# Rescheduling of the first expert-weight loads around the row scatter in the expert phase

A Trainium2 kernel in raw Bass, reviewed for correctness before it was run.

## The reference

~~~python
import numpy as np
import jax
import jax.numpy as jnp
def _softmax(x, axis=-1):
    return jax.nn.softmax(x, axis=axis)
def _gelu(x):
    return jax.nn.gelu(x, approximate=True)
def _silu(x):
    return jax.nn.silu(x)
def _sigmoid(x):
    return jax.nn.sigmoid(x)
def _layernorm(x, axis=-1, eps=1e-05):
    m = jnp.mean(x, axis=axis, keepdims=True)
    v = jnp.var(x, axis=axis, keepdims=True)
    return (x - m) / jnp.sqrt(v + eps)
def _scatter_add(tgt, idx, src, axis=0):
    return tgt.at[idx].add(src)
def _segment_sum(src, seg, n):
    return jax.ops.segment_sum(src, seg, n)
kernel_name = 'mk_seq_preln_d1_jaxref_r4_95ad8f'
def setup_inputs(seed: int=0):
    np.random.seed(seed)
    _w = jnp.asarray
    def _L0_attn_setup():
        import jax, jax.numpy as jnp
        import numpy as np
        B, T, D = (4, 512, 512)
        H = 8
        DK = D // H
        DV = D // H
        KCONV = 4
        L2_EPS = 1e-06
        RMS_EPS = 1e-05
        def short_conv_silu(x, w):
            t = x.shape[1]
            xp = jnp.pad(x, ((0, 0), (KCONV - 1, 0), (0, 0)))
            y = sum((xp[:, i:i + t, :] * w[:, i] for i in range(KCONV)))
            return jax.nn.silu(y)
        def l2norm(x):
            return x * jax.lax.rsqrt(jnp.sum(x * x, axis=-1, keepdims=True) + L2_EPS)
        def delta_rule(q, k, v, beta):
            q = q * q.shape[-1] ** (-0.5)
            qt = jnp.swapaxes(q, 0, 1)
            kt = jnp.swapaxes(k, 0, 1)
            vt = jnp.swapaxes(v, 0, 1)
            bt = jnp.swapaxes(beta, 0, 1)
            def step(S, inp):
                q_, k_, v_, b_ = inp
                u = b_[..., None] * (v_ - jnp.einsum('bhk,bhkv->bhv', k_, S))
                S = S + jnp.einsum('bhk,bhv->bhkv', k_, u)
                o = jnp.einsum('bhk,bhkv->bhv', q_, S)
                return (S, o)
            S0 = jnp.zeros((q.shape[0], q.shape[2], q.shape[3], v.shape[3]), q.dtype)
            _, o = jax.lax.scan(step, S0, (qt, kt, vt, bt))
            return jnp.swapaxes(o, 0, 1)
        key = jax.random.key(seed)
        ks = jax.random.split(key, 10)
        w = 0.02
        return {'hidden_states': jax.random.normal(ks[0], (B, T, D), jnp.float32), 'Wq': jax.random.normal(ks[1], (D, D), jnp.float32) * w, 'Wk': jax.random.normal(ks[2], (D, D), jnp.float32) * w, 'Wv': jax.random.normal(ks[3], (D, D), jnp.float32) * w, 'Wb': jax.random.normal(ks[4], (D, H), jnp.float32) * w, 'conv_q': jax.random.normal(ks[5], (D, KCONV), jnp.float32) * 0.3, 'conv_k': jax.random.normal(ks[6], (D, KCONV), jnp.float32) * 0.3, 'conv_v': jax.random.normal(ks[7], (D, KCONV), jnp.float32) * 0.3, 'norm_w': jnp.ones((DV,), jnp.float32), 'Wo': jax.random.normal(ks[8], (D, D), jnp.float32) * w}
    _L0_attn_in = _L0_attn_setup()
    def _L0_ffn_setup():
        import jax, jax.numpy as jnp
        import numpy as np
        H = 512
        I = 352
        E = 16
        G = 4
        TOPK_GROUP = 2
        K = 4
        SI = 2 * I
        SCALE = 1.0
        NORM = True
        B, S = (4, 128)
        def _swiglu(h):
            g, u = jnp.split(h, 2, axis=-1)
            return jax.nn.silu(g) * u
        def _combine_weights(xt, gate_w):
            T = xt.shape[0]
            scores = jax.nn.softmax(xt @ gate_w.T, axis=-1)
            group_scores = scores.reshape(T, G, E // G).max(axis=-1)
            _, gidx = jax.lax.top_k(group_scores, TOPK_GROUP)
            gmask = jnp.zeros((T, G), bool).at[jnp.arange(T)[:, None], gidx].set(True)
            emask = jnp.repeat(gmask, E // G, axis=1)
            masked = jnp.where(emask, scores, 0.0)
            w, eidx = jax.lax.top_k(masked, K)
            if NORM:
                w = w / (w.sum(-1, keepdims=True) + 1e-20)
            w = w * SCALE
            return jnp.zeros((T, E), xt.dtype).at[jnp.arange(T)[:, None], eidx].add(w)
        key = jax.random.key(seed)
        ks = jax.random.split(key, 6)
        sc = lambda fan_in: 1.0 / np.sqrt(fan_in)
        return {'x': jax.random.normal(ks[0], (B, S, H), jnp.float32), 'gate_w': jax.random.normal(ks[1], (E, H), jnp.float32) * sc(H), 'expert_up_w': jax.random.normal(ks[2], (E, 2 * I, H), jnp.float32) * sc(H), 'expert_down_w': jax.random.normal(ks[3], (E, H, I), jnp.float32) * sc(I), 'shared_up_w': jax.random.normal(ks[4], (2 * SI, H), jnp.float32) * sc(H), 'shared_down_w': jax.random.normal(ks[5], (H, SI), jnp.float32) * sc(SI)}
    _L0_ffn_in = _L0_ffn_setup()
    _d = {'L0_attn_hidden_states': _L0_attn_in['hidden_states'], 'L0_attn_Wq': _L0_attn_in['Wq'], 'L0_attn_Wk': _L0_attn_in['Wk'], 'L0_attn_Wv': _L0_attn_in['Wv'], 'L0_attn_Wb': _L0_attn_in['Wb'], 'L0_attn_conv_q': _L0_attn_in['conv_q'], 'L0_attn_conv_k': _L0_attn_in['conv_k'], 'L0_attn_conv_v': _L0_attn_in['conv_v'], 'L0_attn_norm_w': _L0_attn_in['norm_w'], 'L0_attn_Wo': _L0_attn_in['Wo'], 'L0_ffn_gate_w': _L0_ffn_in['gate_w'], 'L0_ffn_expert_up_w': _L0_ffn_in['expert_up_w'], 'L0_ffn_expert_down_w': _L0_ffn_in['expert_down_w'], 'L0_ffn_shared_up_w': _L0_ffn_in['shared_up_w'], 'L0_ffn_shared_down_w': _L0_ffn_in['shared_down_w']}
    _x0 = _d['L0_attn_hidden_states']
    _d['L0_attn_hidden_states'] = jax.random.normal(jax.random.fold_in(jax.random.key(seed), 1), (1, 2048, 512), dtype=_x0.dtype)
    del _x0
    return _d
def reference(L0_attn_hidden_states, L0_attn_Wq, L0_attn_Wk, L0_attn_Wv, L0_attn_Wb, L0_attn_conv_q, L0_attn_conv_k, L0_attn_conv_v, L0_attn_norm_w, L0_attn_Wo, L0_ffn_gate_w, L0_ffn_expert_up_w, L0_ffn_expert_down_w, L0_ffn_shared_up_w, L0_ffn_shared_down_w):
    def _L0_attn_ref(hidden_states, Wq, Wk, Wv, Wb, conv_q, conv_k, conv_v, norm_w, Wo):
        import jax, jax.numpy as jnp
        import numpy as np
        B, T, D = (4, 512, 512)
        H = 8
        DK = D // H
        DV = D // H
        KCONV = 4
        L2_EPS = 1e-06
        RMS_EPS = 1e-05
        def short_conv_silu(x, w):
            t = x.shape[1]
            xp = jnp.pad(x, ((0, 0), (KCONV - 1, 0), (0, 0)))
            y = sum((xp[:, i:i + t, :] * w[:, i] for i in range(KCONV)))
            return jax.nn.silu(y)
        def l2norm(x):
            return x * jax.lax.rsqrt(jnp.sum(x * x, axis=-1, keepdims=True) + L2_EPS)
        def delta_rule(q, k, v, beta):
            q = q * q.shape[-1] ** (-0.5)
            qt = jnp.swapaxes(q, 0, 1)
            kt = jnp.swapaxes(k, 0, 1)
            vt = jnp.swapaxes(v, 0, 1)
            bt = jnp.swapaxes(beta, 0, 1)
            def step(S, inp):
                q_, k_, v_, b_ = inp
                u = b_[..., None] * (v_ - jnp.einsum('bhk,bhkv->bhv', k_, S))
                S = S + jnp.einsum('bhk,bhv->bhkv', k_, u)
                o = jnp.einsum('bhk,bhkv->bhv', q_, S)
                return (S, o)
            S0 = jnp.zeros((q.shape[0], q.shape[2], q.shape[3], v.shape[3]), q.dtype)
            _, o = jax.lax.scan(step, S0, (qt, kt, vt, bt))
            return jnp.swapaxes(o, 0, 1)
        x = hidden_states
        q = short_conv_silu(x @ Wq, conv_q)
        k = short_conv_silu(x @ Wk, conv_k)
        v = short_conv_silu(x @ Wv, conv_v)
        b, t = (x.shape[0], x.shape[1])
        q = q.reshape(b, t, H, DK)
        k = k.reshape(b, t, H, DK)
        v = v.reshape(b, t, H, DV)
        q = l2norm(q)
        k = l2norm(k)
        beta = jax.nn.sigmoid(x @ Wb)
        o = delta_rule(q, k, v, beta)
        o = o * jax.lax.rsqrt(jnp.mean(o * o, axis=-1, keepdims=True) + RMS_EPS) * norm_w
        o = o.reshape(b, t, H * DV)
        return o @ Wo
    def _L0_ffn_ref(x, gate_w, expert_up_w, expert_down_w, shared_up_w, shared_down_w):
        import jax, jax.numpy as jnp
        import numpy as np
        H = 512
        I = 352
        E = 16
        G = 4
        TOPK_GROUP = 2
        K = 4
        SI = 2 * I
        SCALE = 1.0
        NORM = True
        B, S = (4, 128)
        def _swiglu(h):
            g, u = jnp.split(h, 2, axis=-1)
            return jax.nn.silu(g) * u
        def _combine_weights(xt, gate_w):
            T = xt.shape[0]
            scores = jax.nn.softmax(xt @ gate_w.T, axis=-1)
            group_scores = scores.reshape(T, G, E // G).max(axis=-1)
            _, gidx = jax.lax.top_k(group_scores, TOPK_GROUP)
            gmask = jnp.zeros((T, G), bool).at[jnp.arange(T)[:, None], gidx].set(True)
            emask = jnp.repeat(gmask, E // G, axis=1)
            masked = jnp.where(emask, scores, 0.0)
            w, eidx = jax.lax.top_k(masked, K)
            if NORM:
                w = w / (w.sum(-1, keepdims=True) + 1e-20)
            w = w * SCALE
            return jnp.zeros((T, E), xt.dtype).at[jnp.arange(T)[:, None], eidx].add(w)
        Bq, Sq, _ = x.shape
        xt = x.reshape(-1, H)
        cw = _combine_weights(xt, gate_w)
        out = jnp.zeros_like(xt)
        for e in range(E):
            a = _swiglu(xt @ expert_up_w[e].T)
            out = out + cw[:, e:e + 1] * (a @ expert_down_w[e].T)
        out = out + _swiglu(xt @ shared_up_w.T) @ shared_down_w.T
        return out.reshape(Bq, Sq, H)
    x = L0_attn_hidden_states
    x = x + _L0_attn_ref(_layernorm(x, axis=-1), L0_attn_Wq, L0_attn_Wk, L0_attn_Wv, L0_attn_Wb, L0_attn_conv_q, L0_attn_conv_k, L0_attn_conv_v, L0_attn_norm_w, L0_attn_Wo)
    x = x + _L0_ffn_ref(_layernorm(x, axis=-1), L0_ffn_gate_w, L0_ffn_expert_up_w, L0_ffn_expert_down_w, L0_ffn_shared_up_w, L0_ffn_shared_down_w)
    return x
_drawn_inputs = setup_inputs
def setup_inputs(seed=0):
    import zlib
    import numpy as np
    out = dict(_drawn_inputs(seed))
    spreads = {'L0_attn_norm_w': (1.0, 0.2)}
    factors = {}
    for name, (base, spread) in spreads.items():
        noise = np.random.default_rng([zlib.crc32(name.encode()), seed]).standard_normal(out[name].shape)
        drawn = base * np.exp(spread * noise) if base else spread * noise
        out[name] = jnp.asarray(drawn.astype(out[name].dtype))
    for name, factor in factors.items():
        out[name] = (out[name] * factor).astype(out[name].dtype)
    return out
~~~

## The kernel before

This version passed the check below.

Parts that the change does not touch are left out, as marked.

~~~python
from contextlib import ExitStack
import concourse.bass as bass
from concourse import mybir
F32 = mybir.dt.float32
I32 = mybir.dt.int32
ALU = mybir.AluOpType
ACT = mybir.ActivationFunctionType
AX = mybir.AxisListType
P = 128
T, D = 2048, 512
H, DH = 8, 64
NT = T // P
DC = D // P
HH = H // 2
TAPS = 4
HALO = TAPS - 1
E = 16
LN_EPS, L2_EPS, RMS_EPS = 1e-5, 1e-6, 1e-5
I = 352
IC = [P, P, I - 2 * P]
UPW = DC * 2 * I
DNW = len(IC) * D
def load_expert(eng, buf, up, down, loaded):
    eng.dma_start(buf[:, 0:UPW].rearrange("p (c n) -> p c n", c=DC),
                  up.rearrange("(c p) n -> p c n", p=P)).then_inc(loaded, 16)
# ... lines 26 to 28 left out
PAIRS = NT // 2
PW = 2 * P
C = 64
HB = C // 2
SLOTS = 6
FIRST, LAST = -8, NT + 3
KQ_RING, KT_RING, VH_RING, NP_RING, TT_RING, ACC_RING = 4, 7, 5, 6, 4, 6
FRONT_W = DC * D * 3 + 3 * DC * (HALO + PW) + 2 * D + 2 * DC * PW + ACC_RING * PW + DC * PW + 2 * HB * HB
SHARED_W = 2 * (UPW + DNW)
RW = D + E + 4
B = 32
BLOCKS = P // B
G, TOPG, K = 4, 2, 4
GN = 512
NG = T // GN
TPG = GN // P
UNITS = 2 * len(IC)
NMM = 2 * DC * UNITS + TPG * UNITS
EARLY_MM = NMM + 2 * DC
FILL_AT, FILL = (11, 3), 2
XG_AT = SHARED_W
SA_AT = XG_AT + 2 * DC * GN
SSG_AT = SA_AT + UNITS * GN
FRONT_W = max(FRONT_W, SSG_AT + 2 * GN)
# ... lines 53 to 64 left out
EARLY_UNITS = UNITS + 1
EARLY_TILES = TPG
# ... lines 67 to 140 left out
def attention(nc, es, x_d, wq_d, wk_d, wv_d, wb_d, cq_d, ck_d, cv_d, nw_d, wo_d, gw_d, wup_d, wdn_d, region, wsh,
              route, sh, lg, acc_d, x2n_d, xT_d, xs_d, out):
    def sb(name, shape, dt=F32):
        return es.enter_context(nc.sbuf_tensor(name, shape, dt))
    def sem(name):
        return es.enter_context(nc.semaphore(name))
    def dram(name, shape):
        return nc.dram_tensor(name, shape, F32, kind="Internal").ap()
# ... lines 149 to 167 left out
    LA = [carve(HB * HB) for _ in range(2)]
# ... lines 169 to 183 left out
    NP = [sb(f"NP{i}", [P, H * C]) for i in range(NP_RING)]
    TT = [sb(f"TT{i}", [P, H * C]) for i in range(TT_RING)]
    PT = [sb(f"PT{i}", [P, H * C]) for i in range(2)]
    LX, LT = route["keep"][:, 0:HB * HB], route["keep"][:, HB * HB:2 * HB * HB]
# ... lines 188 to 201 left out
    def bank(name, n=1):
        return es.enter_context(nc.psum_tensor(name, [P, n, D], F32))
# ... lines 204 to 224 left out
    EARLY = 9 * DC
    ROUTE_AT, ROUTE_PARTS = (NT - TPG + 2, 2), 5 + 2 * (NG - 1)
# ... lines 227 to 257 left out
    with nc.Block() as block:
        @block.sync
        def _(sp):
# ... lines 261 to 294 left out
            def load_shared_up(i):
                sp.dma_start(wsh[i][:, 0:UPW].rearrange("p (c n) -> p c n", c=DC),
                             wup_d[E + i].rearrange("(c p) n -> p c n", p=P)).then_inc(s_wup[i], 16)
            def load_shared_down(i):
                sp.dma_start(wsh[i][:, UPW:UPW + 2 * D].rearrange("p (c n) -> p c n", c=2),
                             wdn_d[E + i][0:2 * P, :].rearrange("(c p) n -> p c n", p=P)).then_inc(s_wdn, 16)
                sp.dma_start(wsh[i][0:IC[2], UPW + 2 * D:UPW + DNW], wdn_d[E + i][2 * P:I, :]).then_inc(s_wdn, 16)
            def load_group(gr):
                sp.wait_ge(s_xts, 16 * TPG * (gr + 1))
# ... lines 304 to 935 left out
        def _(dve):
# ... lines 937 to 1016 left out
            def seed(b, i):
                M = LA[b % 2]
# ... lines 1019 to 1047 left out
            Z_PARTS = ((0, 4, 0, 16), (4, 4, 4, 12), (8, 8, 8, 8))
            T_PARTS = ((0, 8, 8), (8, 4, 12), (12, 4, 16))
# ... lines 1050 to 1194 left out
                            shared_gated(n)
                    for j in range(EARLY_TILES):
                        if fill_slot(u, s) == event_slot(down_end(j)):
                            shared_sums(j)
                    part = SLOTS * (u - ROUTE_AT[0]) + s - ROUTE_AT[1]
                    if 0 <= part < ROUTE_PARTS:
                        route_local(part)
                    if u == -3 and s == 1:
                        dve.wait_ge(s_wo, 4 * 16)
                        for c in range(DC):
                            dve.tensor_scalar(wo[:, c, :], wo[:, c, :], nw[:, 0:1], None, ALU.mult).then_inc(s_wos, 1)
NE = E + 2
NQ = K * T // P + E - 1
assert NQ % 2 == 1
NS = 3
def routing(nc, es, counts, scratch, lg, xall, pos, qslot, qexp, tiles_to, s_pos, s_read, s_routed, route, s_xall):
    def sb(name, shape, dt=F32):
        return es.enter_context(nc.sbuf_tensor(name, shape, dt))
    used = [0]
    def part(*shape):
        size = 1
        for n in shape:
            size *= n
        ap = scratch[:, used[0]:used[0] + size]
        used[0] += size
        return ap.rearrange("p (a b) -> p a b", b=shape[1]) if len(shape) == 2 else ap
    sc, rank, sel, s_sel = route["sc"], route["rank"], route["sel"], route["s_sel"]
    both = part(2 * TPG * E * E)
    pa, pb = both[:, 0:TPG * E * E], both[:, TPG * E * E:]
    cmp_ = part(NT, E)
    before, ones = part(P), part(P)
    cnt, seg, inc = part(E, NT), part(E, NT), part(E, NT)
    nti = sb("nti", [P, E], I32)
    nt, one_e, tinc, posf = part(E), part(E), part(E), part(NT, E)
    pj, ids = part(NT, K), part(NT)
    idi = sb("idi", [P, NT], I32)
    qi, qc = sb("qi", [1, NQ]), both[0:1, 0:NQ * E].rearrange("p (q e) -> p q e", e=E)
    qf, q3 = sb("qf", [1, NQ]), sb("q3", [1, NQ])
    pre, tot = counts[:, 0:NT * E], counts[:, NT * E:2 * NT * E]
    s_d, s_k, s_cnt, s_id2 = (es.enter_context(nc.semaphore(n)) for n in (
        "route_chain", "route_consts", "counts_psum", "row_ids"))
    def route_act(act):
        act.wait_ge(route["s_z"], 2)
        z = route["z"][:, NT - TPG:NT, :]
        act.activation(z, z, ACT.Exp).then_inc(route["s_e"], 1)
    def route_pool(pool):
        pool.memset(before[:, :], 1.0).then_inc(s_k, 1)
        pool.memset(ones[:, :], 1.0).then_inc(s_k, 1)
        pool.iota(qi[:, :], pattern=[[1, NQ]], base=0, channel_multiplier=0,
                  allow_small_or_imprecise_dtypes=True).then_inc(s_k, 1)
        pool.iota(idi[:, :], pattern=[[-P, NT]], base=T, channel_multiplier=-1,
                  allow_small_or_imprecise_dtypes=True).then_inc(s_id2, 1)
        pool.wait_ge(s_k, 3)
        pool.affine_select(out=before[:, :], in_=before[:, :], compare_op=ALU.is_gt, fill=0.0,
                           base=0, pattern=[[1, P]], channel_multiplier=-1).then_inc(s_k, 1)
    def route_pe(pe):
        pe.wait_ge(s_k, 4)
        pe.wait_ge(s_sel, 2)
        flat = sel[:, :, :].rearrange("p t e -> p (t e)")
        pe.matmul(pre[:, :], before[:, :], flat, start=True, stop=True).then_inc(s_cnt, 1)
        pe.matmul(tot[:, :], ones[:, :], flat, start=True, stop=True).then_inc(s_cnt, 1)
    def route_dve(dve):
        n = [0]
        def mark(ins):
            ins.then_inc(s_d, 1)
            n[0] += 1
        def marked():
            if n[0]:
                dve.wait_ge(s_d, n[0])
        def link(ins):
            mark(ins)
            marked()
        for step in range(7):
            local_routing(dve, mark, marked, lg, route["z"], sc, rank, sel, route["mx"], route["sm"], route["gs"],
                          route["grank"], route["gsel"], route["tri"], pa, pb, route["s_z"], route["s_e"], s_sel,
                          NT - TPG, TPG, step)
        link(dve.memset(seg[:, :, :], 1.0))
        link(dve.memset(seg[:, :, 0:1], 0.0))
        link(dve.memset(one_e[:, :], 1.0))
        dve.wait_ge(s_cnt, 2)
        link(dve.tensor_copy(cnt[:, :, :], tot[:, :].rearrange("p (t e) -> p e t", e=E)))
        link(dve.tensor_tensor_scan(inc[:, :, :].rearrange("p e t -> p (e t)"),
                                    seg[:, :, :].rearrange("p e t -> p (e t)"),
                                    cnt[:, :, :].rearrange("p e t -> p (e t)"), 0.0, ALU.mult, ALU.add))
        link(dve.tensor_tensor(cnt[:, :, :], inc[:, :, :], cnt[:, :, :], ALU.subtract))
        link(dve.tensor_scalar(nti[:, :], inc[:, :, NT - 1], float(P - 1), None, ALU.add))
        link(dve.tensor_scalar(nti[:, :], nti[:, :], 7, None, ALU.logical_shift_right))
        link(dve.tensor_scalar(nt[:, :], nti[:, :], 1.0, None, ALU.max))
        link(dve.tensor_tensor_scan(tinc[:, :], one_e[:, :], nt[:, :], 0.0, ALU.mult, ALU.add))
        link(dve.tensor_copy(tiles_to[:, :], tinc[0:1, :]))
        link(dve.tensor_tensor(nt[:, :], tinc[:, :], nt[:, :], ALU.subtract))
        link(dve.scalar_tensor_tensor(out=cnt[:, :, :], in0=nt[:, :].unsqueeze(2).to_broadcast([P, E, NT]),
                                      scalar=float(P), in1=cnt[:, :, :], op0=ALU.mult, op1=ALU.add))
        dve.tensor_tensor(posf[:, :, :], pre[:, :].rearrange("p (t e) -> p t e", e=E),
                          cnt[:, :, :].rearrange("p e t -> p t e"), ALU.add).then_inc(s_read, 1)
        dve.wait_ge(s_read, 1)
        for j in range(K):
            link(dve.tensor_scalar(sel[:, :, :], rank[:, :, :], float(j), None, ALU.is_equal))
            link(dve.tensor_tensor(cmp_[:, :, :], sel[:, :, :], posf[:, :, :], ALU.mult))
            link(dve.tensor_reduce(pj[:, :, j], cmp_[:, :, :], AX.X, ALU.add))
        dve.wait_ge(s_id2, 1)
        link(dve.tensor_copy(ids[:, :], idi[:, :]))
        dve.wait_ge(s_xall, 16 * NG)
        dve.tensor_copy(xall[:, :, D:D + E], sc[:, :, :]).then_inc(s_pos, 1)
        dve.tensor_copy(xall[:, :, D + E:RW], ids[:, :].unsqueeze(2).to_broadcast([P, NT, RW - D - E])).then_inc(s_pos, 1)
        dve.tensor_copy(pos[:, :, :], pj[:, :, :]).then_inc(s_pos, 1)
        dve.wait_ge(s_k, 4)
        link(dve.tensor_tensor(qc[:, :, :], qi[:, :].unsqueeze(2).to_broadcast([1, NQ, E]),
                               tinc[0:1, :].unsqueeze(1).to_broadcast([1, NQ, E]), ALU.is_ge))
        link(dve.tensor_reduce(qf[:, :], qc[:, :, :], AX.X, ALU.add))
        link(dve.tensor_scalar(qf[:, :], qf[:, :], float(E - 1), None, ALU.min))
        link(dve.tensor_copy(qexp[:, :], qf[:, :]))
        link(dve.tensor_copy(q3[:, :], qf[:, :]))
        for m in range(NS, E, NS):
            link(dve.tensor_scalar(qc[:, :, 0], qf[:, :], float(m), -float(NS), ALU.is_ge, ALU.mult))
            link(dve.tensor_tensor(q3[:, :], q3[:, :], qc[:, :, 0], ALU.add))
        dve.tensor_copy(qslot[:, :], q3[:, :]).then_inc(s_routed, 1)
    return route_act, route_pool, route_pe, route_dve
def experts(nc, es, wup_d, wdn_d, xs_d, acc_d, x2n_d, xT_d, lg, pos, qslot, qexp, tiles_to, wsh, route, sh, out):
    N = GN
    COUNTS_AT = EARLY_UNITS + 2
    BY_POOL = range(EARLY_UNITS, 2 * UNITS)
    def sb(name, shape, dt=F32):
        return es.enter_context(nc.sbuf_tensor(name, shape, dt))
    def sem(name):
        return es.enter_context(nc.semaphore(name))
    w = sb("w", [P, NS, UPW + DNW])
    ident = sb("ident2", [P, P])
    acc = sb("acc_all", [P, NT - EARLY_TILES, D])
    xall = sb("xall", [P, NT, RW])
    ups = [sb(f"ups{i}", [P, N]) for i in range(2)]
    xg, sa, ssg = sh["xg"], sh["sa"], sh["ssg"]
    xs = [sb(f"xs{i}", [P, D]) for i in range(2)]
    xsT = [sb(f"xsT{i}", [P, DC, P]) for i in range(2)]
    g, a = sb("g", [P, I]), sb("a", [P, I])
    aT = sb("aT", [P, len(IC), P])
    y = [sb(f"y{i}", [P, D]) for i in range(2)]
    mt = [sb(f"mt{i}", [P, RW - D]) for i in range(2)]
    wq, ix = [sb(f"wq{i}", [P, 1]) for i in range(2)], [sb(f"ix{i}", [P, 1], I32) for i in range(2)]
    def bank(n):
        return es.enter_context(nc.psum_tensor(n, [P, N], F32))
    pG, pU = [bank(f"pG{i}") for i in range(2)], [bank(f"pU{i}") for i in range(2)]
    pD = [bank(f"pD{i}") for i in range(TPG)]
    pA, pYq = pD[1], pD[2]
    s_w, s_accl, s_id = sem("weights_loaded"), sem("acc_loaded"), sem("ident_ready")
    s_xall, s_ups = sem("x2n_loaded"), sem("up_copied")
    s_xgl, s_sgp, s_sup, s_ssg, s_sa, s_sdn, s_sacc = (sh[n] for n in (
        "xg_loaded", "gate_psum", "up_psum", "silu", "gated", "down_psum", "added"))
    s_scat = sem("rows_scattered")
    s_xl, s_ml = [sem(f"slots_loaded{i}") for i in range(2)], [sem(f"slot_meta{i}") for i in range(2)]
    s_add, s_ex, s_base = sem("rows_added"), sem("meta_taken"), sem("base_stored")
    s_xT, s_gp, s_g, s_up, s_a, s_aTp, s_aT, s_yp, s_y = (sem(n) for n in (
        "slotsT_ready", "gate_psum", "gate_silu", "up_psum", "gated_ready", "gatedT_psum",
        "gatedT_ready", "y_psum2", "y_ready"))
    SD = 3
    def wup(part, k):
        return wsh[part][:, 2 * I * k:2 * I * (k + 1)]
    def wdn(part, c):
        return wsh[part][:, UPW + D * c:UPW + D * (c + 1)]
    def sdown(j):
        return pD[1 + j % SD]
    def run_slots(eng, body):
        body(0, 0)
        body(1, 1)
        with eng.Fori(1, (NQ - 3) // 2) as pair:
            body(2 * pair, 0)
            body(2 * pair + 1, 1)
        body(NQ - 3, 0)
        body(NQ - 2, 1)
        body(NQ - 1, 0)
        body(NQ, 1)
    def first(q):
        return isinstance(q, int) and q == 0
    def last(q):
        return isinstance(q, int) and q >= NQ - 1
    def end(q):
        return isinstance(q, int) and q == NQ
    def wait_pos(eng, s, value):
        if not (isinstance(value, int) and value <= 0):
            eng.wait_ge(s, value)
    s_pos, s_read, s_routed = sem("pos_ready"), sem("counts_read"), sem("routed")
    route_act, route_pool, route_pe, route_dve = routing(nc, es, pD[0], w[:, 2], lg, xall, pos, qslot, qexp, tiles_to,
                                                         s_pos, s_read, s_routed, route, s_xall)
    with nc.Block() as block:
        @block.sync
        def _(sp):
            def load_group(gr):
                for i in range(TPG):
                    sp.dma_start(xg[gr % 2][:, :, P * i:P * i + P],
                                 xT_d[TPG * gr + i].rearrange("p (c n) -> p c n", c=DC)).then_inc(s_xgl[gr % 2], 16)
            xv = x2n_d.rearrange("(t p) d -> p t d", p=P)
            for gr in range(NG):
                sp.dma_start(xall[:, TPG * gr:TPG * gr + TPG, 0:D], xv[:, TPG * gr:TPG * gr + TPG, :]).then_inc(s_xall, 16)
                if gr == 2:
                    load_group(2)
            for gr in range(1, NG):
                i = TPG * (gr - 1)
                sp.dma_start(acc[:, i:i + TPG, :], acc_d.rearrange("(t p) d -> p t d", p=P)
                             [:, i + TPG:i + 2 * TPG, :]).then_inc(s_accl, 16)
                sp.wait_ge(s_accl, 16 * gr)
            for s in range(2):
                load_expert(sp, w[:, s], wup_d[s], wdn_d[s], s_w)
                sp.wait_ge(s_w, 48 * (s + 1))
            sp.wait_ge(s_sup, 2 * UNITS)
            load_group(3)
            sp.wait_ge(s_routed, 1)
            load_expert(sp, w[:, 2], wup_d[2], wdn_d[2], s_w)
            ov = out.rearrange("b (t p) d -> p (b t) d", p=P)
            for gr in range(1, NG):
                i = TPG * (gr - 1)
                sp.wait_ge(s_sacc, TPG * (gr + 1))
                sp.dma_start(ov[:, i + TPG:i + 2 * TPG, :], acc[:, i:i + TPG, :]).then_inc(s_base, 16)
            for s in range(NS, E):
                sp.wait_ge(s_w, 48 * s)
                done = sp.value_load(tiles_to[0:1, s - NS:s - NS + 1], min_val=1, max_val=NQ)
                sp.wait_ge(s_yp, done)
                sp.nop(nofuse=True)
                sp.wait_ge(s_id, 2)
                load_expert(sp, w[:, s % NS], wup_d[s], wdn_d[s], s_w)
            sp.wait_ge(s_base, 16 * (NG - 1))
            sp.wait_ge(s_add, 16 * NQ)
        @block.gpsimd
        def _(pool):
            route_pool(pool)
            pool.memset(ident[:, :], 0.0).then_inc(s_id, 1)
            pool.wait_ge(s_id, 1)
            pool.affine_select(out=ident[:, :], in_=ident[:, :], compare_op=ALU.not_equal, fill=1.0,
                               base=0, pattern=[[-1, P]], channel_multiplier=1).then_inc(s_id, 1)
            for n in BY_POOL:
                c, m = n % UNITS, IC[n % len(IC)]
                pool.wait_ge(s_ssg, n + 1)
                pool.wait_ge(s_ups, n + 1 - EARLY_UNITS)
                pool.tensor_tensor(sa[0:m, c, :], ssg[n % 2][0:m, :], ups[n % 2][0:m, :], ALU.mult).then_inc(s_sa, 1)
            pool.wait_ge(s_pos, 3)
            for i in range(NT):
                for j in range(K):
                    pool.indirect_dma_start(out=xs_d[:, :], out_offset=bass.IndirectOffsetOnAxis(
                        ap=pos[:, i, j:j + 1], axis=0), in_=xall[:, i, :], in_offset=None).then_inc(s_scat, 16)
            pool.wait_ge(s_base, 16 * (NG - 1))
            flat = out.rearrange("b t d -> (b t) d")
            def body(q, par):
                if first(q):
                    return
                pool.wait_ge(s_y, q)
                pool.wait_ge(s_ex, q)
                if not (isinstance(q, int) and q < 2):
                    pool.wait_ge(s_add, (q - 1) * 16)
                pool.nop(nofuse=True)
                pool.wait_ge(s_id, 2)
                pool.indirect_dma_start(out=flat, out_offset=bass.IndirectOffsetOnAxis(ap=ix[1 - par][:, 0:1], axis=0),
                                        in_=y[1 - par][:, :], in_offset=None, bounds_check=T - 1, oob_is_err=False,
                                        compute_op=ALU.add).then_inc(s_add, 16)
            run_slots(pool, body)
        @block.scalar
        def _(act):
            def silu(n):
                m = IC[n % len(IC)]
                act.wait_ge(s_sa, n - 1)
                act.wait_ge(s_sgp, n + 1)
                act.activation(ssg[n % 2][0:m, :], pG[n % 2][0:m, :], ACT.Silu).then_inc(s_ssg, 1)
            def up_copy(n):
                m = IC[n % len(IC)]
                act.wait_ge(s_sup, n + 1)
                act.activation(ups[n % 2][0:m, :], pU[n % 2][0:m, :], ACT.Copy).then_inc(s_ups, 1)
            xv = xs_d.rearrange("(q a i) c -> q i a c", a=BLOCKS, i=B)
            mv = xs_d.rearrange("(q p) c -> q p c", p=P)
            def load_rows(q, par):
                if not (isinstance(q, int) and q < 2):
                    act.wait_ge(s_xT, q - 1)
                for b in range(BLOCKS):
                    act.dma_start(xs[par][B * b:B * b + B, :].rearrange("p (a c) -> p a c", a=BLOCKS),
                                  xv[q][:, :, P * b:P * b + P]).then_inc(s_xl[par], 16)
            def load_meta(q, par):
                if not (isinstance(q, int) and q < 2):
                    act.wait_ge(s_ex, q - 1)
                act.dma_start(mt[par][:, :], mv[q][:, D:RW]).then_inc(s_ml[par], 16)
            def body(q, par):
                if first(q):
                    act.wait_ge(s_scat, 16 * NT * K)
                    load_rows(0, 0)
                    load_meta(0, 0)
                    load_rows(1, 1)
                if not (isinstance(q, int) and q >= NQ - 2):
                    load_rows(q + 2, par)
                if not last(q):
                    load_meta(q + 1, 1 - par)
                if not end(q):
                    act.wait_ge(s_gp, q + 1)
                    wait_pos(act, s_a, q)
                    act.activation(g[:, :], pG[0][:, 0:I], ACT.Silu).then_inc(s_g, 1)
                if not first(q):
                    act.wait_ge(s_aTp, q)
                    wait_pos(act, s_yp, q - 1)
                    act.activation(aT[:, 0:2, :], pA[:, 0:2 * P].rearrange("p (c n) -> p c n", c=2), ACT.Copy)\
                       .then_inc(s_aT, 1)
                    act.activation(aT[0:IC[2], 2, :], pA[0:IC[2], 2 * P:3 * P], ACT.Copy).then_inc(s_aT, 1)
                if not first(q):
                    act.wait_ge(s_yp, q)
                    act.wait_ge(s_ex, q)
                    if not (isinstance(q, int) and q < 3):
                        act.wait_ge(s_add, (q - 2) * 16)
                    act.activation(y[1 - par][:, :], pYq[:, :], ACT.Copy, scale=wq[1 - par][:, 0:1]).then_inc(s_y, 1)
            route_act(act)
            for n in range(EARLY_UNITS, NG * UNITS):
                silu(n)
                if n in BY_POOL:
                    up_copy(n)
            run_slots(act, body)
        @block.vector
        def _(dve):
            def gated(n):
                c, m = n % UNITS, IC[n % len(IC)]
                if c == 0:
                    dve.wait_ge(s_sdn, TPG * (n // UNITS))
                dve.wait_ge(s_ssg, n + 1)
                dve.wait_ge(s_sup, n + 1)
                dve.tensor_tensor(sa[0:m, c, :], ssg[n % 2][0:m, :], pU[n % 2][0:m, :], ALU.mult)\
                   .then_inc(s_sa, 1)
            def accumulate(j):
                dve.wait_ge(s_sdn, j + 1)
                dve.wait_ge(s_accl, 16 * (j // TPG))
                dve.tensor_tensor(acc[:, j - TPG, :], acc[:, j - TPG, :], sdown(j)[:, :], ALU.add).then_inc(s_sacc, 1)
            def turn_rows(q, par):
                dve.wait_ge(s_xl[par], (q - par) * 32 + 64)
                wait_pos(dve, s_up, q - 1)
                dve.transpose(xsT[par][:, :, :].rearrange("p k (a i) -> p a k i", a=BLOCKS),
                              xs[par][:, :].rearrange("p (a k j) -> p a k j", a=BLOCKS, k=DC)).then_inc(s_xT, 1)
            def take_meta(q, par):
                expert = dve.value_load(qexp[0:1, bass.ds(q, 1)], min_val=0, max_val=E - 1)
                dve.wait_ge(s_ml[par], (q - par) * 8 + 16)
                if not (isinstance(q, int) and q < 2):
                    dve.wait_ge(s_y, q - 1)
                    dve.wait_ge(s_add, (q - 1) * 16)
                dve.tensor_copy(wq[par][:, :], mt[par][:, bass.ds(expert, 1)])
                dve.tensor_scalar(ix[par][:, :], mt[par][:, E:E + 1], -1.0, float(T), ALU.mult, ALU.add).then_inc(s_ex, 1)
            def body(q, par):
                if first(q):
                    turn_rows(0, 0)
                if not last(q):
                    turn_rows(q + 1, 1 - par)
                if not end(q):
                    dve.wait_ge(s_g, q + 1)
                    dve.wait_ge(s_up, q + 1)
                    wait_pos(dve, s_aTp, q)
                    dve.tensor_tensor(a[:, :], g[:, :], pU[0][:, 0:I], ALU.mult).then_inc(s_a, 1)
                    take_meta(q, par)
            route_dve(dve)
            for gr in range(1, NG):
                if gr > 1:
                    for c in range(UNITS):
                        gated(UNITS * gr + c)
                for i in range(TPG):
                    accumulate(TPG * gr + i)
            dve.wait_ge(s_routed, 1)
            run_slots(dve, body)
        @block.tensor
        def _(pe):
            def up(n):
                gr, c = divmod(n, UNITS)
                part, m = c // len(IC), IC[c % len(IC)]
                if c == 0:
                    pe.wait_ge(s_xgl[gr % 2], 16 * TPG * (gr // 2 + 1))
                pe.wait_ge(s_sa, n - 1)
                for p, off, done in ((pG[n % 2], 0, s_sgp), (pU[n % 2], I, s_sup)):
                    for k in range(DC):
                        at = off + P * (c % len(IC))
                        mm = pe.matmul(p[0:m, :], wup(part, k)[:, at:at + m], xg[gr % 2][:, k, :],
                                       start=(k == 0), stop=(k == DC - 1))
                    mm.then_inc(done, 1)
            def down(j):
                gr, i = divmod(j, TPG)
                if i == 0:
                    pe.wait_ge(s_sa, UNITS * (gr + 1))
                pe.wait_ge(s_sacc, max(TPG, j + 1 - SD))
                for c in range(UNITS):
                    part, m = c // len(IC), IC[c % len(IC)]
                    mm = pe.matmul(sdown(j)[:, :], sa[0:m, c, P * i:P * i + P], wdn(part, c % len(IC))[0:m, :],
                                   start=(c == 0), stop=(c == UNITS - 1))
                mm.then_inc(s_sdn, 1)
            def body(q, par):
                if not end(q):
                    slot = pe.value_load(qslot[0:1, bass.ds(q, 1)], min_val=0, max_val=NS - 1)
                    expert = pe.value_load(qexp[0:1, bass.ds(q, 1)], min_val=0, max_val=E - 1)
                    pe.wait_ge(s_xT, q + 1)
                    pe.wait_ge(s_w, expert * 48 + 48)
                    wait_pos(pe, s_g, q)
                    for k in range(DC):
                        mm = pe.matmul(pG[0][:, 0:I], xsT[par][:, k, :], w[:, bass.ds(slot, 1), 2 * I * k:2 * I * k + I],
                                       start=(k == 0), stop=(k == DC - 1))
                    mm.then_inc(s_gp, 1)
                if not first(q):
                    before = pe.value_load(qslot[0:1, bass.ds(q - 1, 1)], min_val=0, max_val=NS - 1)
                    down = w[:, bass.ds(before, 1), :]
                    pe.wait_ge(s_a, q)
                    wait_pos(pe, s_aT, 2 * (q - 1))
                    for c in range(3):
                        mm = pe.transpose(pA[0:IC[c], c * P:(c + 1) * P], a[:, P * c:P * c + IC[c]], ident[:, :])
                    mm.then_inc(s_aTp, 1)
                if not end(q):
                    wait_pos(pe, s_a, q)
                    for k in range(DC):
                        mm = pe.matmul(pU[0][:, 0:I], xsT[par][:, k, :],
                                       w[:, bass.ds(slot, 1), 2 * I * k + I:2 * I * (k + 1)],
                                       start=(k == 0), stop=(k == DC - 1))
                    mm.then_inc(s_up, 1)
                if not first(q):
                    pe.wait_ge(s_aT, 2 * q)
                    wait_pos(pe, s_y, q - 1)
                    for c in range(3):
                        m = IC[c]
                        mm = pe.matmul(pYq[:, :], aT[0:m, c, :], down[0:m, :, UPW + D * c:UPW + D * (c + 1)],
                                       start=(c == 0), stop=(c == 2))
                    mm.then_inc(s_yp, 1)
            pe.wait_ge(s_id, 2)
            for gr in range(1, NG):
                for n in range(max(EARLY_UNITS, UNITS * gr), UNITS * gr + UNITS):
                    up(n)
                    if n == COUNTS_AT:
                        route_pe(pe)
                for i in range(TPG):
                    down(TPG * gr + i)
            pe.wait_ge(s_sacc, NT)
            pe.wait_ge(s_routed, 1)
            run_slots(pe, body)
def program(nc, x, wq, wk, wv, wb, cq, ck, cv, nw, wo, gw, wup, wdn, out):
    with ExitStack() as es:
        lg = es.enter_context(nc.sbuf_tensor("lg", [P, NT, E], F32))
        pos = es.enter_context(nc.sbuf_tensor("pos", [P, NT, K], I32))
        qslot = es.enter_context(nc.sbuf_tensor("qslot", [1, NQ], I32))
        qexp = es.enter_context(nc.sbuf_tensor("qexp", [1, NQ], I32))
        tiles_to = es.enter_context(nc.sbuf_tensor("tiles_to", [1, E], I32))
        xs_d = nc.dram_tensor("slot_rows", (NQ * P, RW), F32, kind="Internal").ap()
        region = es.enter_context(nc.sbuf_tensor("front_region", [P, FRONT_W], F32))
        wsh = [region[:, (UPW + DNW) * i:(UPW + DNW) * (i + 1)] for i in range(2)]
        keep = es.enter_context(nc.sbuf_tensor("route_keep", [P, 2 * HB * HB], F32))
        def sem(name):
            return es.enter_context(nc.semaphore(name))
# ... lines 1632 to 1647 left out
        route["tri"] = es.enter_context(nc.sbuf_tensor("tri", [P, E, E], F32))
        x2n_d = nc.dram_tensor("x2_normed", (T, D), F32, kind="Internal").ap()
        xT_d = nc.dram_tensor("x2n_turned", (NT, P, D), F32, kind="Internal").ap()
        acc_d = nc.dram_tensor("partial_sums", (T, D), F32, kind="Internal").ap()
# ... lines 1652 to 1656 left out
_INS = ['L0_attn_hidden_states', 'L0_attn_Wq', 'L0_attn_Wk', 'L0_attn_Wv', 'L0_attn_Wb', 'L0_attn_conv_q',
        'L0_attn_conv_k', 'L0_attn_conv_v', 'L0_attn_norm_w', 'L0_attn_Wo']
def kernel(**inputs):
# ... lines 1660 to 1672 left out
    for n, a in laid.items():
        a = np.ascontiguousarray(a)
        arrays[f"in_{n}"] = a
        args.append(nc.dram_tensor(f"in_{n}", a.shape, mybir.dt.from_np(a.dtype), kind="ExternalInput").ap())
    args.append(nc.dram_tensor("out_0", (1, T, D), F32, kind="ExternalOutput").ap())
# ... lines 1678 to 1681 left out
~~~

## The change

The loads of experts 0, 1 and 2 move later in the sync queue, to the tail of the row scatter, so that earlier DMA time goes to group 3 of the shared expert. The sync engine paces the three loads by scatter progress, starting them once 48, 56 and 64 of the 64 scatters are counted. The Pool engine keeps only a couple of scatters outstanding by waiting on the scatter count before each issue. Group 3 of the shared expert is fetched earlier as a result.

~~~diff
--- before.py
+++ after.py
@@ -1391,18 +1391,20 @@
                 i = TPG * (gr - 1)
                 sp.dma_start(acc[:, i:i + TPG, :], acc_d.rearrange("(t p) d -> p t d", p=P)
                              [:, i + TPG:i + 2 * TPG, :]).then_inc(s_accl, 16)
                 sp.wait_ge(s_accl, 16 * gr)
-            for s in range(2):
-                load_expert(sp, w[:, s], wup_d[s], wdn_d[s], s_w)
-                sp.wait_ge(s_w, 48 * (s + 1))
             sp.wait_ge(s_sup, 2 * UNITS)
             load_group(3)
-            sp.wait_ge(s_routed, 1)
-            load_expert(sp, w[:, 2], wup_d[2], wdn_d[2], s_w)
             ov = out.rearrange("b (t p) d -> p (b t) d", p=P)
             for gr in range(1, NG):
                 i = TPG * (gr - 1)
+                if gr == 2:
+                    for s in range(3):
+                        sp.wait_ge(s_scat, 16 * (48, 56, 64)[s])
+                        if s == 2:
+                            sp.wait_ge(s_routed, 1)
+                        load_expert(sp, w[:, s], wup_d[s], wdn_d[s], s_w)
+                        sp.wait_ge(s_w, 48 * (s + 1))
                 sp.wait_ge(s_sacc, TPG * (gr + 1))
                 sp.dma_start(ov[:, i + TPG:i + 2 * TPG, :], acc[:, i:i + TPG, :]).then_inc(s_base, 16)
             for s in range(NS, E):
                 sp.wait_ge(s_w, 48 * s)
@@ -1427,8 +1429,9 @@
                 pool.tensor_tensor(sa[0:m, c, :], ssg[n % 2][0:m, :], ups[n % 2][0:m, :], ALU.mult).then_inc(s_sa, 1)
             pool.wait_ge(s_pos, 3)
             for i in range(NT):
                 for j in range(K):
+                    least(pool, s_scat, 16 * (K * i + j - 1))
                     pool.indirect_dma_start(out=xs_d[:, :], out_offset=bass.IndirectOffsetOnAxis(
                         ap=pos[:, i, j:j + 1], axis=0), in_=xall[:, i, :], in_offset=None).then_inc(s_scat, 16)
             pool.wait_ge(s_base, 16 * (NG - 1))
             flat = out.rearrange("b t d -> (b t) d")
~~~

## The check

The check is the build for the chip, then a run in the instruction-level simulator with its race detector on. The run must end, and the outputs must be finite and agree with the reference within bounds. The ways it can end:

A. it passes
B. a data race: two accesses to the same memory (SBUF, PSUM or DRAM) that nothing orders, a PSUM bank conflict among them
C. a semaphore race: a wait that different increments can meet, or an increment or clear that is not ordered with a wait and can change what the wait sees
D. deadlock or hang: instructions wait on each other for ever, whether the build finds the cycle, the simulator stops, or the run times out
E. NaN or inf turns up in an output or on the way
F. wrong values: finite, but they differ from the reference by more than the check allows
G. a read of memory that was never written or still holds another tile's data, or an access out of bounds
H. the build refuses the kernel: no space, an operand or instruction that the hardware rules do not allow, or a check of the builder such as low-precision accumulation
I. the chip stops the program with an error

## The review, before the run

**Semaphore `s_scat` (highest risk).** Before the change, 64 indirect DMAs each added 16 and the only waiter was ACT, at `16 * NT * K` = 1024. That is the full total, so only one set of increments could meet it. The change adds waits at partial totals.

Pool now runs `least(pool, s_scat, 16 * (K * i + j - 1))` before scatter n = K*i+j. At that point scatters 0..n-1 have been issued, worth 16n, and the wait asks for 16(n-1).
- Take n = 2. Scatters 0 and 1 are both in flight and the wait is for 16. Either completion meets it.
- Take n = 3. The wait is for 32 with three issued. Any two of the three meet it.
- Nothing in the code retires a particular scatter, so an old one may stay open while later ones fill the count.

A full drain would need `16 * (K * i + j)`.

SP's `sp.wait_ge(s_scat, 16 * (48, 56, 64)[s])` has the same trouble. At 768, Pool may already have issued scatter 48 and, after its own wait for 768, scatter 49. Which 48 completions were counted is open. At 896 it is the same. Only 1024 is a full total.

The Trainium skill's "DMA: Bandwidth & Descriptors" states that completion is not FIFO per issuing engine. It also says that two in-flight DMAs sharing a semaphore can satisfy a wait with the wrong one's increments.

The visible code elsewhere respects this:
- `s_accl` loads are followed by `sp.wait_ge(s_accl, 16 * gr)`.
- `load_expert` is followed by `sp.wait_ge(s_w, 48 * (s + 1))`.
- `s_xl`, `s_ml` and `s_xgl` are split by parity, and `s_wup` is split per part.

The new throttle is a partial wait while another increment of the same semaphore is in flight. No data depends on it, since the waits only pace traffic. A detector that trusts order within the Pool DMA queue would therefore accept it.

**Deadlock.** SP blocks at `gr == 2` until 768. Scatters need `s_pos` ≥ 3, which `route_dve` raises, and that needs `s_xall` = 64 and the counts. SP has issued all `xall` loads earlier. The group-1 store needs `s_sacc` ≥ 8, which needs PE units 7..11, Pool products and DVE sums, but no expert weights. `s_routed` comes before DVE's accumulates. `load_group(3)` precedes the blocking part, so group 3 can finish. Pool's `s_base` wait comes after all scatters. No cycle found.

**`w[:, 2]` as routing scratch.** The load of expert 2 still follows `sp.wait_ge(s_routed, 1)`, and now also all scatters, which follow `s_pos`. Safe.

**`w[:, 0]`, `w[:, 1]`.** No reader before `pe.wait_ge(s_w, expert * 48 + 48)`. The three loads are drained one after another at 48, 96 and 144. The later `48 * s` wait at s = 3 is already met. Safe.

**`xg[1]`.** `load_group(3)` still follows `sp.wait_ge(s_sup, 2 * UNITS)`, i.e. 12 units. `s_xgl[1]` reaches 128 for `gr` = 3. Safe.

**`acc` and `out`.** Stores still wait on `s_sacc` = 8, 12, 16. Pool's accumulating DMAs still wait on `s_base` = 48, and SP waits for 48 and all of `s_add` at the end. Safe.

**`xs_d`.** ACT still waits for 1024 before `load_rows`. Rows and indices are unchanged. No new race.

**`least`.** It is not visible and must be a module-level helper that skips non-positive values, because the first two calls pass -16 and 0. This is a small build risk.

**Numerics, shapes, PSUM.** Arithmetic, operand shapes and bank use are untouched.

The least trusted place is the pair formed by the one-behind `least(pool, s_scat, ...)` and SP's waits at 768 and 896.

Chances: A 36%, B 3%, C 50%, D 4%, E 1%, F 1%, G 1%, H 3%, I 1%.

Forecast: C

## The result

The version failed with a semaphore race.

~~~text
SemaphoreRace: Pool (I-8636) waits for semaphore $212 rows_scattered >= 16, which can be met by Pool (I-8630) (incremented it to 16) and also by Pool (I-8633) (incremented it to 32): on hardware the wait may pass after either.
~~~

## The repair

A later version passed the same check. Against the failing version:

~~~diff
--- before.py
+++ after.py
@@ -1334,19 +1334,19 @@
     def bank(n):
         return es.enter_context(nc.psum_tensor(n, [P, N], F32))
     pG, pU = [bank(f"pG{i}") for i in range(2)], [bank(f"pU{i}") for i in range(2)]
     pD = [bank(f"pD{i}") for i in range(TPG)]
     pA, pYq = pD[1], pD[2]
     s_w, s_accl, s_id = sem("weights_loaded"), sem("acc_loaded"), sem("ident_ready")
     s_xall, s_ups = sem("x2n_loaded"), sem("up_copied")
     s_xgl, s_sgp, s_sup, s_ssg, s_sa, s_sdn, s_sacc = (sh[n] for n in (
         "xg_loaded", "gate_psum", "up_psum", "silu", "gated", "down_psum", "added"))
-    s_scat = sem("rows_scattered")
+    s_scat = [sem(f"rows_scattered{i}") for i in range(2)]
     s_xl, s_ml = [sem(f"slots_loaded{i}") for i in range(2)], [sem(f"slot_meta{i}") for i in range(2)]
     s_add, s_ex, s_base = sem("rows_added"), sem("meta_taken"), sem("base_stored")
     s_xT, s_gp, s_g, s_up, s_a, s_aTp, s_aT, s_yp, s_y = (sem(n) for n in (
         "slotsT_ready", "gate_psum", "gate_silu", "up_psum", "gated_ready", "gatedT_psum",
         "gatedT_ready", "y_psum2", "y_ready"))
     SD = 3
     def wup(part, k):
         return wsh[part][:, 2 * I * k:2 * I * (k + 1)]
     def wdn(part, c):
@@ -1393,19 +1393,19 @@
                              [:, i + TPG:i + 2 * TPG, :]).then_inc(s_accl, 16)
                 sp.wait_ge(s_accl, 16 * gr)
             sp.wait_ge(s_sup, 2 * UNITS)
             load_group(3)
             ov = out.rearrange("b (t p) d -> p (b t) d", p=P)
             for gr in range(1, NG):
                 i = TPG * (gr - 1)
                 if gr == 2:
                     for s in range(3):
-                        sp.wait_ge(s_scat, 16 * (48, 56, 64)[s])
+                        sp.wait_ge(s_scat[1], 16 * (24, 28, 32)[s])
                         if s == 2:
                             sp.wait_ge(s_routed, 1)
                         load_expert(sp, w[:, s], wup_d[s], wdn_d[s], s_w)
                         sp.wait_ge(s_w, 48 * (s + 1))
                 sp.wait_ge(s_sacc, TPG * (gr + 1))
                 sp.dma_start(ov[:, i + TPG:i + 2 * TPG, :], acc[:, i:i + TPG, :]).then_inc(s_base, 16)
             for s in range(NS, E):
                 sp.wait_ge(s_w, 48 * s)
                 done = sp.value_load(tiles_to[0:1, s - NS:s - NS + 1], min_val=1, max_val=NQ)
@@ -1424,21 +1424,21 @@
                                base=0, pattern=[[-1, P]], channel_multiplier=1).then_inc(s_id, 1)
             for n in BY_POOL:
                 c, m = n % UNITS, IC[n % len(IC)]
                 pool.wait_ge(s_ssg, n + 1)
                 pool.wait_ge(s_ups, n + 1 - EARLY_UNITS)
                 pool.tensor_tensor(sa[0:m, c, :], ssg[n % 2][0:m, :], ups[n % 2][0:m, :], ALU.mult).then_inc(s_sa, 1)
             pool.wait_ge(s_pos, 3)
             for i in range(NT):
                 for j in range(K):
-                    least(pool, s_scat, 16 * (K * i + j - 1))
+                    least(pool, s_scat[j % 2], 16 * ((K * i + j) // 2))
                     pool.indirect_dma_start(out=xs_d[:, :], out_offset=bass.IndirectOffsetOnAxis(
-                        ap=pos[:, i, j:j + 1], axis=0), in_=xall[:, i, :], in_offset=None).then_inc(s_scat, 16)
+                        ap=pos[:, i, j:j + 1], axis=0), in_=xall[:, i, :], in_offset=None).then_inc(s_scat[j % 2], 16)
             pool.wait_ge(s_base, 16 * (NG - 1))
             flat = out.rearrange("b t d -> (b t) d")
             def body(q, par):
                 if first(q):
                     return
                 pool.wait_ge(s_y, q)
                 pool.wait_ge(s_ex, q)
                 if not (isinstance(q, int) and q < 2):
                     pool.wait_ge(s_add, (q - 1) * 16)
@@ -1467,19 +1467,20 @@
                 for b in range(BLOCKS):
                     act.dma_start(xs[par][B * b:B * b + B, :].rearrange("p (a c) -> p a c", a=BLOCKS),
                                   xv[q][:, :, P * b:P * b + P]).then_inc(s_xl[par], 16)
             def load_meta(q, par):
                 if not (isinstance(q, int) and q < 2):
                     act.wait_ge(s_ex, q - 1)
                 act.dma_start(mt[par][:, :], mv[q][:, D:RW]).then_inc(s_ml[par], 16)
             def body(q, par):
                 if first(q):
-                    act.wait_ge(s_scat, 16 * NT * K)
+                    for i in range(2):
+                        act.wait_ge(s_scat[i], 16 * NT * K // 2)
                     load_rows(0, 0)
                     load_meta(0, 0)
                     load_rows(1, 1)
                 if not (isinstance(q, int) and q >= NQ - 2):
                     load_rows(q + 2, par)
                 if not last(q):
                     load_meta(q + 1, 1 - par)
                 if not end(q):
                     act.wait_ge(s_gp, q + 1)
~~~

## Why

**The fault.** The change puts a wait inside the scatter loop:

`least(pool, s_scat, 16 * (K * i + j - 1))`

The scatter that follows it adds 16 to the same semaphore. With n = K * i + j, scatters 0 to n-1 are already issued at that point and are worth 16n. The wait asks for 16(n-1), so one scatter's worth of increments may still be missing, and nothing says which scatter that is.

**The message, by arithmetic.** The only Pool wait on `rows_scattered` is this one. It asks for 16 where 16 * (4i + j - 1) = 16, so 4i + j = 2, which is i = 0, j = 2. That is the waiter, I-8636. Only scatters 0 and 1 precede it on the semaphore, so they are I-8630 and I-8633.

In the simulated order they raised the count to 16 and 32. If scatter 1 finished first, it would raise the count to 16 and the wait would pass after it instead. The tool says exactly this: the wait "may pass after either". This is the first wait with a positive threshold. The calls for n = 0 and 1 ask for -16 and 0.

SP's new waits for 768 and 896 have the same shape; its wait for 1024 is a full total. Before the count reaches 768, Pool can have issued scatters 0 to 48, which is 49, so any 48 of them would do. The same holds at 896. The one printed message does not cover these.

**What the repair does.** It splits the semaphore in two and waits on the half that the next scatter will raise:

`least(pool, s_scat[j % 2], 16 * ((K * i + j) // 2))`

K is 4, so j % 2 is the parity of n. Exactly n // 2 scatters of that parity precede scatter n, for n even or odd. Every Pool wait on the pair is now the full total issued so far on its semaphore, with nothing else in flight on it. Scatter n-1 sits on the other semaphore and may still be open, so the depth of two is kept.

SP's line `sp.wait_ge(s_scat[1], 16 * (24, 28, 32)[s])` is also unambiguous. The 24 odd scatters end at n = 47, and the next odd one, n = 49, is itself held until 384. So 384 needs all 24. The same holds at 448, and 512 is the final total. ACT's single wait for 1024 becomes two waits for 512, each a full total.

This cures the ambiguity; it does not hide it from the checker. The declaration, the `.then_inc(s_scat[j % 2], 16)` and the ACT and SP lines belong to the same split. The moved expert loads and the earlier `load_group(3)` are kept as they were, and the later version passed with them, so they are not the fault.

**Not settled.** No run separates the Pool change from the SP change. One semaphore with a full wait, `16 * (K * i + j)`, should also be unambiguous for Pool and SP, at the cost of one scatter in flight (not run).

## On a chip

The ambiguity is real on a chip: the Trainium skill's "DMA: Bandwidth & Descriptors" says that a DMA's engines finish independently and that a wait on a semaphore shared by two in-flight DMAs can pass on the later one's increments. In this kernel the code suggests little harm, because the partial waits only pace scatters and weight loads, ACT still waited for the full 1024 before reading `xs_d`, and PE still waited on `s_w`. No chip run is shown.

## The review in hindsight

The review was right, and the step that decided it was counting issued scatters against the threshold: "Take n = 2. Scatters 0 and 1 are both in flight and the wait is for 16. Either completion meets it." That is the wait the tool reported. It also named the full drain that would have been unambiguous and the parity-split semaphores used elsewhere in the kernel, which is the form the repair took.

One flaw is real. "No data depends on it, since the waits only pace traffic. A detector that trusts order within the Pool DMA queue would therefore accept it." That the waits guard no data does not bear on whether different increments can meet them. Trust in queue order was supposed, against the skill page cited just above. This left 36% on a pass, more than the arithmetic supported.

## What to carry to other kernels

When a change adds a throttle that leaves one DMA outstanding, compare each wait's threshold with the total that can have been issued on that semaphore by then. If the threshold is below that total and nothing held the later DMAs back until the count had reached it, different increments can meet it, even with one issuing engine and even if the wait guards no data. Rotate one semaphore per slot in flight, so that each throttle wait is the full total issued so far on its own semaphore. Then recount every other waiter on the split semaphore, including those on other engines.
